# A change to a kernel

A Trainium2 kernel in raw Bass. Each change is traced through the code before it is run; then its result is given, and at the end why.

## The inputs

From the reference program:

~~~python
kernel_name = 'mk_decoder_preln_d1_seqx_r4_80fc40'
~~~

The reference program's inputs, by name, type and shape:

~~~text
x: float32 [8, 256, 512]
ctx_512: float32 [8, 256, 128]
L0_attn_Wq: float32 [512, 512]
L0_attn_Wkv: float32 [512, 256]
L0_attn_Wo: float32 [512, 512]
L0_attn_bo: float32 [512]
L0_ffn_gate_w: float32 [32, 512]
L0_ffn_gate_bias: float32 [32]
L0_ffn_w1: float32 [32, 512, 256]
L0_ffn_w2: float32 [32, 256, 512]
L0_ffn_w3: float32 [32, 512, 256]
L0_ffn_shared_gate: float32 [512, 512]
L0_ffn_shared_up: float32 [512, 512]
L0_ffn_shared_down: float32 [512, 512]
~~~

## The kernel

This version passes the check below. Parts that the changes do not touch are left out, as marked.

~~~python
import numpy as np
import concourse.bass as bass
from concourse import mybir
from contextlib import ExitStack
F32 = mybir.dt.float32
F32R = mybir.dt.float32r
BF16 = mybir.dt.bfloat16
U32 = mybir.dt.uint32
ALU = mybir.AluOpType
ACT = mybir.ActivationFunctionType
AX = mybir.AxisListType
P = 128
B, S, D = 8, 256, 512
N = B * S
NT = N // P
DC = D // P
H, KVH, HD = 16, 4, 32
REP = H // KVH
GLOB = 64
SQ = S - GLOB
XH, XKV, XD = 32, 8, 16
XREP = XH // XKV
NE, TOPK, F, CAP = 32, 4, 256, 128
GRP = 4
EPG = NE // GRP
EPS = 1e-5
NEG = -1e30
SPLIT_ROWS = 3 * HD
ALIBI_ROWS = 4
SHIFT_ROWS = 2
XSPLIT_ROWS = 6 * XD
EU = 10
FETCH = 14
YR = 6
RING = 6
XRING = 3
PIECES = B * 6
POOLED = 26
FIRST_PIECE = {2: 0, 3: 2, 4: 6, 5: 10, 6: 14, 7: 18, 8: 22}
PIECE_SLOTS = 8
ABSENT = 65535
def piece(i):
    return i // 6, i % 6 < 4, i % 6 if i % 6 < 4 else i % 6 - 4
def hiddens_before(i):
    return i // 6 * 4 + min(i % 6, 4)
def downs_before(i):
    return i // 6 * 2 + max(i % 6 - 4, 0)
def _round_bits(a, bits):
    a = np.asarray(a, np.float64)
    m, e = np.frexp(a)
    return np.ldexp(np.rint(m * 2.0 ** bits) / 2.0 ** bits, e).astype(np.float32)
def constants():
    p = np.arange(P)
    upper = np.where(p[None, :] > p[:, None], 0.0, NEG).astype(np.float32)
    masks = np.stack([np.tile(upper, (1, 4)), np.tile(upper.T, (1, 4))], 1)
# ... lines 56 to 70 left out
    iota = np.tile(np.arange(NE, dtype=np.float32), (P, 1))
    small = np.concatenate([np.tile(first, (P, 1)), iota], 1)
# ... lines 73 to 77 left out
def build(nc, x, ctx, wq, wkv, wo, bo, gw, gb, w1, w2, w3, sg, su, sd,
          c_masks, c_mats, c_qrows, c_krows, c_small, c_token, c_slots, out):
    st = ExitStack()
    def sb(name, shape, dt=F32):
        return st.enter_context(nc.sbuf_tensor(name, shape, dt))
    def ps(name, cols):
        return st.enter_context(nc.psum_tensor(name, [P, cols], F32))
    def sem(name):
        return st.enter_context(nc.semaphore(name))
    def dram(name, shape, dt=F32):
        return nc.dram_tensor(name, shape, dt, kind="Internal").ap()
    with st:
# ... lines 90 to 107 left out
        ARENA = 35328
        arena = sb("arena", [P, ARENA + XRING * DC * S])
        xt3 = arena[:, ARENA:].rearrange("p (b c n) -> p b c n", b=XRING, c=DC)
        top = [0]
        def place(cols, dt=F32):
            a = arena[:, top[0]:top[0] + cols]
            top[0] += cols
            assert top[0] <= ARENA, top[0]
            if dt is not F32:
                a = a.bitcast(dt)
            return a
        wq_s = place(DC * D).rearrange("p (c n) -> p c n", c=DC)
        wkv_s = place(DC * 2 * P).rearrange("p (c n) -> p c n", c=DC)
        wo_s = place(DC * D).rearrange("p (c n) -> p c n", c=DC)
        xn1, xn2 = place(2 * D), place(2 * D)
        xt_at = top[0]
        xt = place(DC * S).rearrange("p (c n) -> p c n", c=DC)
        ctx_s = place(2 * P)
        cwb = place(S)
        dg = place(2 * P)
        kh, kl = place(S, dt=F32R), place(S, dt=F32R)
        fetch_at = top[0]
        vt = place(S)
        vs = place(3 * P).rearrange("p (s n) -> p s n", s=3)
        at = place(DC * S).rearrange("p (c n) -> p c n", c=DC)
        xn3_at = top[0]
        xn3 = place(2 * D)
        ox_at = top[0]
        qf = place(DC * SQ).rearrange("p (c n) -> p c n", c=DC)
        qh = place(DC * SQ, dt=F32R).rearrange("p (c n) -> p c n", c=DC)
        ql = place(DC * SQ, dt=F32R).rearrange("p (c n) -> p c n", c=DC)
        ox = arena[:, ox_at:ox_at + XKV * S]
        xr_at = top[0]
        xr = place(DC * S)
        xp = [place(DC * S // 2, dt=BF16) for _ in range(3)]
        kr = place(S)
        kp = [place(S // 2, dt=BF16) for _ in range(3)]
        qxs_at = top[0]
        qxs = place(XH * S // 2, dt=BF16).rearrange("p (h n) -> p h n", h=XH)
        kxs = [place(XKV * S // 2, dt=BF16).rearrange("p (h n) -> p h n", h=XKV) for _ in range(2)]
        vx = place(2 * XKV * 2 * XD).rearrange("p (t h c) -> p t h c", t=2, h=XKV)
        ex_at = top[0]
        ex = [place(512) for _ in range(4)]
        e4 = [arena[:, a:a + 512] for a in (xt_at, xt_at + 512, xr_at, xr_at + 512)]
        tmp, junk_at = place(D), top[0]
        junk = place(D)
        sg_at = top[0]
        sg_s = place(DC * D).rearrange("p (c n) -> p c n", c=DC)
        su_s = place(DC * D).rearrange("p (c n) -> p c n", c=DC)
        sd_s = place(DC * D).rearrange("p (c n) -> p c n", c=DC)
        ht_at = top[0]
        ht_sh = place(DC * S).rearrange("p (c n) -> p c n", c=DC)
        th_sh = place(S)
        gate_sh, up_sh = place(S), place(S)
        down_sh = arena[:, top[0] - 2 * S:top[0]]
        assert top[0] == ARENA, top[0]
        nxh, nxl = ([sb(f"{n}{h}", [XH // 2, S], BF16) for h in range(2)] for n in ("nxh", "nxl"))
        nmx = sb("nmx", [H, SQ])
# ... lines 166 to 173 left out
        rx = sb("rx", [P, XH])
# ... lines 175 to 190 left out
        tot = sb("tot", [P, 2])
        slot_u = sb("slot_u", [P, 2 * TOPK], U32)
        sdat = sb("sdat", [P, 2 * TOPK, 2], U32)
        def view(src, at_, cols):
            return src[:, at_:at_ + cols]
        WCOLS = 3 * DC * F
        homes = ([(arena, r * WCOLS) for r in range(3)] + [(arena, xr_at)]
                 + [(arena, qxs_at + r * WCOLS) for r in range(3)] + [(arena, sg_at + r * WCOLS) for r in range(2)]
                 + [(arena, ARENA)])
        assert len(homes) == EU and WCOLS <= XRING * DC * S and 3 * WCOLS <= fetch_at and xr_at + WCOLS <= qxs_at
        assert qxs_at + 3 * WCOLS <= junk_at and sg_at + 2 * WCOLS <= ht_at
        h13 = [view(src, at_, 2 * DC * F).rearrange("p (a c f) -> p a c f", a=2, c=DC) for src, at_ in homes]
        h2 = [view(src, at_ + 2 * DC * F, 2 * D).rearrange("p (c n) -> p c n", c=2) for src, at_ in homes]
        xgt = [view(arena, xn3_at + r * D, D).rearrange("p (c n) -> p c n", c=DC) for r in range(2)]
        th_e = [view(arena, junk_at + r * F, F) for r in range(2)]
        he = [view(arena, ht_at + DC * S + r * F, F) for r in range(2)]
        hte = [view(arena, ht_at + r * 2 * P, 2 * P).rearrange("p (c n) -> p c n", c=2) for r in range(2)]
        ye = ([view(arena, ox_at + r * D, D) for r in range(4)] + [view(res, (2 * 4 + r) * D, D) for r in range(2)])
        fetched = ([view(arena, fetch_at + r * D, D) for r in range(3)]
                   + [view(res, (2 * 2 + r) * D, D) for r in range(4)] + [view(arena, ht_at + 4 * P, D)]
                   + [view(res, (2 * slot_ + t) * D, D) for slot_ in (5, 0, 1) for t in range(2)])
        assert len(fetched) == FETCH and len(ye) == YR and 4 * D <= xr_at - ox_at and fetch_at + 3 * D <= xn3_at
        iw = sb("iw", [P, NE * 2], U32)
        half_ids = sb("half_ids", [P, 2, NE], U32)
        pt, qa, qx, va, vb = ps("pt", 1024), ps("qa", 1024), ps("qx", 1024), ps("va", 512), ps("vb", 512)
        abank = [qa[:, 0:512], qa[:, 512:1024]]
        xbank = [qx[:, 0:512], qx[:, 512:1024]]
        quad = abank + xbank
        duo = [qa, qx]
        piece_bank = [pt[:, 512:1024], abank[0], pt[:, 512:1024], va[:, :]]
        xo_bank = [va[:, :], va[:, :], pt[:, :]]
        names = """mats_in const_in ident_ready const_moved const_ready clear x_in x1_in wkv_in wq_in w_in shared_in ctx_in
            ln1_stats ln2_stats ln3_stats ln1_rstd ln2_rstd ln3_rstd ln1_shift ln3_shift xn1 xn2 xn3 abs_sum diag x_t xt_ready cw_t
            cwb_ready k_t k_split vt_ready v_t v_ready q_t q_scaled q_hi q_split
            bo_added ks_in qs_in s_unit s_max m_t m_rows shift_in st_unit e_ready pv_done at_ready
            wo_done c_t c_hi c_rem c_mid c_split vx_ready kxs_in n_t n_hi n_rem n_mid n_split
            qxs1_in qxs2_in xs_unit x_max xm_t x_rows xshift1_in xshift2_in xst_unit xe_ready xpv_done ox_ready xo_t x2
            xnd_out t3_t xt3_ready g_t th_ready chosen dve iw_in
            pos_t slot_ready sdat_ready half_ids init_out sc_out
            sh_gu sh_th sh_free sh_sig sh_ga sh_h sh_down sh_added
# ... lines 231 to 238 left out
        def tile(b, t, n=1):
            at_ = b % RING * (2 * D) + t * D
            return res[:, at_:at_ + n * D]
        def bank_of(i):
            if i >= POOLED:
                return abank[0] if i % 2 else pt[:, 512:1024]
            k = max(k for k in FIRST_PIECE if FIRST_PIECE[k] <= i)
            return piece_bank[i - FIRST_PIECE[k] + (2 if k == 2 else 0)]
        def wait_evicted(engine, i):
            if i < POOLED:
                engine.wait_ge(s["sh_free"], i + 1)
            elif piece(i)[1]:
                engine.wait_ge(s["sh_h"], hiddens_before(i) + 1)
            else:
                engine.wait_ge(s["sh_added"], downs_before(i) + 1)
        def pieces_ending(k, v):
            at_ = v - (16 if k == 2 else 0)
            if k in FIRST_PIECE and at_ >= 0 and at_ % PIECE_SLOTS == PIECE_SLOTS - 1:
                return [FIRST_PIECE[k] + at_ // PIECE_SLOTS]
            return []
        def pipelined(engine):
            def run(body):
                body(0, a=True, x=False, g=False, n=True)
                body(1, a=True, x=True, g=False, n=True)
                for k in range(2, B - 1):
                    body(k, a=True, x=True, g=True, n=True)
                body(B - 1, a=True, x=True, g=True, n=False)
                body(B, a=False, x=True, g=True, n=False)
                body(B + 1, a=False, x=False, g=True, n=False)
            return run
        wait_register = {}
        def hold(engine, semaphore, count):
            if isinstance(count, int):
                engine.wait_ge(semaphore, count)
                return
            if engine.engine not in wait_register:
                wait_register[engine.engine] = engine.alloc_register("wait_count")
            engine.reg_mov(wait_register[engine.engine], count)
            engine.wait_ge(s["const_ready"], 1)
            engine.wait_ge(semaphore, wait_register[engine.engine])
        AT_QUERY = (-1, -1, -1, 1)
        AT_CONTEXT, AT_THIRD, AT_LOGITS, AT_TANH = 7, (11, 13), (20, 21), 22
        AT_SELF = (17, 18, 19, 21, 22, 24, 25, 27)
        AT_HALF, AT_ROWS = 17, 29
        AT_SLOTS = (7, 15, 23, 31)
        STEPS = {v: [v] for v in range(26)} | {30: [26], 31: [27]}
        HELD = [[28, 29], [30, 31]]
        LEAD = 5
        AT_OUT, AT_NORM, AT_FIRST = 20, 26, 25
        XU = 32
        XW = XU // 2
        AU = 8
        Q_ROWS = ((0, 0, "n_hi"), (1, 0, "n_hi"), (4, 0, "n_hi"), (2, 1, "n_mid"), (3, 1, "n_mid"), (5, 2, "n_split"))
        XHH = XH // 2
        def query_half(engine, half, m, part):
            engine.dma_start(qxs[m:XSPLIT_ROWS:6, half * XHH:half * XHH + XHH],
                             xp[part][:, half * 2 * S:half * 2 * S + 2 * S]).then_inc(s[f"qxs{half + 1}_in"], 16)
        def query_at(h):
            c, h8 = h // 8, h % 8
            return c // 2 * XHH + h8 * 2 + c % 2
        @block.sync
        def _(sp):
            def go(dst, src, signal):
                sp.dma_start(dst, src).then_inc(s[signal], 16)
            rows = x.rearrange("b (u p) d -> p (b u) d", p=P)
            out_rows = out.rearrange("b (u p) d -> p (b u) d", p=P)
            def tokens(b):
                return tile(b, 0, 2).rearrange("p (t d) -> p t d", t=2)
            def gate_or_up_in(e, a):
                sp.dma_start(h13[e % EU][:, a], (w1, w3)[a][e].rearrange("(c p) f -> p c f", c=DC)
                             ).then_inc(wg_in[e % EU], 16)
            def down_in(e):
                sp.dma_start(h2[e % EU], w2[e].rearrange("(c p) d -> p c d", c=2)).then_inc(wg_in[e % EU], 16)
            def expert_in(e):
                for a in range(2):
                    gate_or_up_in(e, a)
                down_in(e)
# ... lines 316 to 327 left out
            def later_loads():
                go(wo_s, wo.rearrange("(c p) n -> p c n", p=P), "w_in")
                go(tokens(1), rows[:, 2:4], "x1_in")
                go(gw_s[:], gw.rearrange("(c p) n -> p c n", p=P), "w_in")
                for b in range(2, RING):
                    go(tokens(b), rows[:, 2 * b:2 * b + 2], "x_in")
                go(slot_table, c_slots, "init_out")
                sp.wait_ge(s["const_moved"], 1)
                for dst, src in ((sg_s, sg), (su_s, su), (sd_s, sd)):
                    go(dst, src.rearrange("(c p) n -> p c n", p=P), "shared_in")
            @pipelined(sp)
            def _(k, a, x, g, n):
# ... lines 340 to 355 left out
                if a:
                    sp.wait_ge(s["c_split"], k + 1)
                    if k >= 2:
                        sp.wait_ge(s["xst_unit"], k * XU - XU)
                    for m, part in enumerate((0, 1, 0, 1, 2, 0)):
                        go(kxs[k % 2][m:XSPLIT_ROWS:6], kp[part], "kxs_in")
# ... lines 362 to 364 left out
                if k == B:
                    sp.wait_ge(s["n_t"], B)
                    sp.wait_ge(s["vx_ready"], B)
                    sp.wait_ge(s["kxs_in"], B * 96)
                    sp.wait_ge(s["qxs1_in"], B * 96)
                    sp.wait_ge(s["qxs2_in"], B * 96)
                    sp.wait_ge(s["st_unit"], B * AU)
                    for e in range(4):
                        expert_in(e)
                def row_half(half):
                    heads = slice(half * XHH, half * XHH + XHH)
                    sp.wait_ge(s["x_rows"], k * 2 - 1 + half)
                    go(qxs[96:97, heads], nxh[half][:], f"xshift{half + 1}_in")
                    go(qxs[97:98, heads], nxl[half][:], f"xshift{half + 1}_in")
                if x:
                    row_half(0)
# ... lines 381 to 388 left out
                if a:
                    if x:
                        sp.wait_ge(s["xst_unit"], k * XU - XU // 2)
                    for m, part, signal in Q_ROWS:
                        sp.wait_ge(s[signal], k + 1)
                        query_half(sp, 0, m, part)
                    if x:
                        sp.wait_ge(s["xst_unit"], k * XU)
                    for m, part, _ in Q_ROWS[:3]:
                        query_half(sp, 1, m, part)
            sp.wait_ge(s["xpv_done"], B * XW)
            sp.wait_ge(s["x2"], B * 3)
            for e in range(4, 7):
                expert_in(e)
            for b in range(POOLED // 6, B):
                sp.wait_ge(s["sh_added"], b * 2 + 2)
                sp.dma_start(out_rows[:, b * 2:b * 2 + 2], tokens(b)).then_inc(final_out[b], 16)
            for e in range(7, EU):
                expert_in(e)
            for e in range(EU, NE + 1):
                if e < NE:
                    sp.wait_ge(s["up_done"], e - EU + 1)
# ... lines 411 to 418 left out
        def _(pool):
            def norm_scale(n, count):
                pool.wait_ge(s[f"ln{n}_stats"], count)
                nc.gpsimd.tensor_tensor(stats[n][2][:], stats[n][1][:, :, 1], power[:], ALU.pow
                                        ).then_inc(s[f"ln{n}_rstd"], 1)
            def norm_shift(n, count):
                hold(pool, s[f"ln{n}_rstd"], count)
                nc.gpsimd.tensor_tensor(shift[n][:], shift[n][:], stats[n][2][:], ALU.mult
                                        ).then_inc(s[f"ln{n}_shift"], 1)
# ... lines 428 to 430 left out
            nc.gpsimd.memset(seen[:], 0.0)
            nc.gpsimd.memset(vx, 1.0).then_inc(s["const_ready"], 1)
            pool.wait_ge(s["const_ready"], 1)
            norm_scale(1, 1)
# ... lines 435 to 440 left out
            def shared_out(i):
                b, up, m = piece(i)
                pool.wait_ge(s["sh_free"], i + 1)
                if up:
                    n = hiddens_before(i)
                    nc.gpsimd.tensor_scalar(th_sh, th_sh, 1.0, None, ALU.add).then_inc(s["sh_sig"], 1)
                    pool.wait_ge(s["sh_sig"], n + 1)
                    nc.gpsimd.tensor_tensor(th_sh, th_sh, gate_sh, ALU.mult).then_inc(s["sh_ga"], 1)
                    pool.wait_ge(s["sh_ga"], n + 1)
                    if m == 0:
                        pool.wait_ge(s["sh_down"], b * 2)
                    nc.gpsimd.tensor_tensor(ht_sh[:, m, :], th_sh, up_sh, ALU.mult).then_inc(s["sh_h"], 1)
                else:
                    nc.gpsimd.tensor_tensor(tile(b, m), tile(b, m), down_sh, ALU.add).then_inc(s["sh_added"], 1)
# ... lines 455 to 503 left out
            pool.wait_ge(s["sc_out"], B * 2 * TOPK * 16)
            pool.wait_ge(s["xnd_out"], B * 16)
            pool.wait_ge(s["ks_in"], B * 96)
            pool.wait_ge(s["x2"], B * 3)
# ... lines 508 to 512 left out
            def fetch(e):
                if e >= FETCH:
                    pool.wait_ge(s["xe_t"], e - FETCH + 1)
                nc.gpsimd.indirect_dma_start(
                    fetched[e % FETCH], None, xnd, bass.IndirectOffsetOnAxis(ap=ids[:, e, 0:1], axis=0),
                    bounds_check=N - 1, oob_is_err=False).then_inc(fetch_in[e % FETCH], 16)
            pool.wait_ge(s["wo_done"], B * 2)
            for e in range(3):
# ... lines 521 to 550 left out
        def _(act):
            def copy(dst, src, signal, func=ACT.Copy, **kw):
                nc.scalar.activation(dst, src, func, **kw).then_inc(s[signal], 1)
            def norm_apply(n, b, dst):
                act.wait_ge(s[f"ln{n}_shift"], b + 1)
                for t in range(2):
                    op = nc.scalar.activation(dst[:, t * D:t * D + D], tile(b, t), ACT.Identity,
                                              bias=shift[n][:, t:t + 1], scale=stats[n][2][:, t:t + 1])
                op.then_inc(s[f"xn{n}"], 1)
            def token_sums(b, part=None):
                for p in range(3) if part is None else [part]:
                    if p == 0:
                        act.wait_ge(s["xn1"], b + 1)
                    if p < 2:
                        copy(junk, xn1[:, p * D:p * D + D], "abs_sum", ACT.Abs, accum_out=asum[:, p:p + 1])
                        act.wait_ge(s["abs_sum"], b * 3 + p + 1)
                    else:
                        copy(asum[:], asum[:], "abs_sum", ACT.Exp, scale=-1.0)
# ... lines 569 to 583 left out
            def shared_copies(i):
                b, up, m = piece(i)
                bank = bank_of(i)
                if up:
                    n = hiddens_before(i)
                    act.wait_ge(s["sh_gu"], n + 1)
                    act.wait_ge(s["sh_h"], n)
                    act.wait_ge(s["sh_added"], downs_before(i))
                    nc.scalar.activation(th_sh, bank[:, 0:S], ACT.Tanh, scale=0.5)
                    nc.scalar.activation(gate_sh, bank[:, 0:S], ACT.Copy, scale=0.5)
                    copy(up_sh, bank[:, S:2 * S], "sh_free")
                else:
                    act.wait_ge(s["sh_down"], downs_before(i) + 1)
                    act.wait_ge(s["sh_h"], hiddens_before(i))
                    act.wait_ge(s["sh_added"], downs_before(i))
                    copy(down_sh, bank, "sh_free")
            def shared_tanh(i):
                if piece(i)[1]:
                    n = hiddens_before(i)
                    act.wait_ge(s["sh_gu"], n + 1)
                    act.wait_ge(s["sh_h"], n)
                    copy(th_sh, bank_of(i)[:, 0:S], "sh_th", ACT.Tanh, scale=0.5)
            @pipelined(act)
            def _(k, a, x, g, n):
                if a:
                    act.wait_ge(s["cw_t"], k + 1)
                    copy(cwb, qa[:, 0:S], "cwb_ready", scale=float(HD) ** -0.5)
                    act.wait_ge(s["k_t"], k + 1)
                    act.wait_ge(s["ks_in"], k * 96)
                    nc.scalar.activation(kh, va[:, 0:S], ACT.Copy)
                    copy(vt, va[:, S:2 * S], "vt_ready")
                    act.wait_ge(s["q_scaled"], k + 1)
                    copy(qh, qf, "q_hi")
                if g:
                    if k > 2:
                        act.wait_ge(s["xnd_out"], k * 16 - 32)
                    if not x:
                        shared_tanh(POOLED + 1)
                    norm_apply(3, k - 2, xn3)
                def third_out(t):
                    act.wait_ge(s["t3_t"], 2 * k - 3 + t)
                    if k - 2 >= XRING:
                        act.wait_ge(s["sh_gu"], (k - 1 - XRING) * DC)
                    copy(xt3[:, (k - 2) % XRING, :, t * P:t * P + P],
                         pt[:, 0:512].rearrange("p (c n) -> p c n", c=DC), "xt3_ready")
                for v in range(XU):
                    if a and v == AT_CONTEXT - 3:
                        act.wait_ge(s["v_t"], k + 1)
                        copy(vs, va[:, 0:3 * P].rearrange("p (s n) -> p s n", s=3), "v_ready")
                    if a and v == AT_CONTEXT + 1:
                        act.wait_ge(s["c_t"], k + 1)
                        copy(kp[0], va[:, 0:S], "c_hi")
                    if a and v == AT_CONTEXT + 3:
                        act.wait_ge(s["c_rem"], k + 1)
                        copy(kp[1], kr, "c_mid")
                    if g and v in AT_THIRD:
                        if not x and v == AT_THIRD[1]:
                            shared_tanh(POOLED + 4)
                        third_out(AT_THIRD.index(v))
                    if g and v == AT_TANH:
                        if not x:
                            shared_tanh(POOLED + 5)
                        act.wait_ge(s["g_t"], k - 1)
                        copy(sc[:], vb[:, S:S + 2 * NE].rearrange("p (t e) -> p t e", t=2), "th_ready", ACT.Tanh,
                             scale=0.5)
                        if not x:
                            shared_tanh(POOLED + 6)
                            shared_tanh(POOLED + 7)
                    if v < XU - 1:
                        for i in pieces_ending(k, v):
                            shared_copies(i)
                def cross(v):
                    act.wait_ge(s["xst_unit"], k * XU - XU + v + 1)
                    if v >= 4:
                        act.wait_ge(s["xpv_done"], k * XW - XW + (v - 4) // 2 + 1)
                    copy(ex[v % 4], xbank[v % 2], "xe_ready", ACT.Exp, scale=float(XD) ** -0.5)
                    if v % 8 == 1 and v > 8:
                        pair_out(v // 8 - 1)
                def pair_out(pair):
                    act.wait_ge(s["xpv_done"], k * XW - XW + pair * 4 + 4)
                    copy(ox[:, pair * 512:pair * 512 + 512], vb[:, :], "ox_ready")
                def tokens_out():
                    act.wait_ge(s["x_t"], k + 2)
                    copy(xt, qa[:].rearrange("p (c n) -> p c n", c=DC), "xt_ready")
                if x:
                    for v in range(LEAD):
                        cross(v)
                        if v == 2:
                            for i in pieces_ending(k, XU - 1):
                                shared_copies(i)
                    if not a:
# ... lines 675 to 701 left out
                if a:
                    if x:
                        act.wait_ge(s["xst_unit"], k * XU)
                    for m, part, signal in Q_ROWS[3:]:
                        act.wait_ge(s[signal], k + 1)
# ... lines 707 to 710 left out
            def expert_tokens(e):
                act.wait_ge(s["xe_t"], e + 1)
                if e >= 2:
                    act.wait_ge(s["up_done"], e - 1)
                copy(xgt[e % 2], pt[:, 0:D].rearrange("p (c n) -> p c n", c=DC), "xe_tr")
            for i in range(POOLED + 10, PIECES):
                shared_tanh(i)
            act.wait_ge(s["t3_t"], B * 2)
            act.wait_ge(s["xnd_out"], B * 16)
            act.wait_ge(s["x2"], B * 3)
            expert_tokens(0)
# ... lines 722 to 733 left out
        def _(dve):
            v_ = nc.vector
            chain = {"base": 0, "n": 0}
            def link(ins):
                chain["n"] += 1
                ins.then_inc(s["dve"], 1)
                hold(dve, s["dve"], chain["base"] + chain["n"])
            def norm_tile(n, b, t):
                return v_.bn_stats(stats[n][0][:, t, :], tile(b, t))
            def norm_stats(n):
                bnst, mv, _ = stats[n]
                for t in range(2):
                    op = v_.bn_aggr(mv[:, t, :], bnst[:, t, :])
                link(op)
                if n != 2:
                    v_.tensor_scalar(shift[n][:], mv[:, :, 0], -1.0, None, ALU.mult)
                v_.tensor_scalar(mv[:, :, 1], mv[:, :, 1], EPS, None, ALU.add).then_inc(s[f"ln{n}_stats"], 1)
            def norm_apply(n, b, dst):
                _, mv, rstd = stats[n]
                dve.wait_ge(s[f"ln{n}_rstd"], b + 1)
                for t in range(2):
                    by_dim = dst[:, t * D:t * D + D].rearrange("p (c d h) -> p c h d", c=DC, d=XD)
                    op = v_.tensor_scalar(by_dim, tile(b, t).rearrange("p (c h d) -> p c h d", c=DC, d=XD),
                                          mv[:, t, 0:1], rstd[:, t:t + 1], ALU.subtract, ALU.mult)
                op.then_inc(s[f"xn{n}"], 1)
            def token_weights(b):
                dve.wait_ge(s["abs_sum"], b * 3 + 3)
                link(v_.tensor_scalar(asum[:], asum[:], 1.0, None, ALU.add))
                link(v_.reciprocal(asum[:], asum[:]))
                for t in range(2):
                    op = v_.tensor_scalar(dg[:, t * P:t * P + P], ident[:], asum[:, t:t + 1], None, ALU.mult)
                op.then_inc(s["diag"], 1)
# ... lines 766 to 842 left out
            def _(k, a, x, g, n):
# ... lines 844 to 847 left out
                def queries():
                    dve.wait_ge(s["q_t"], k + 1)
                    dve.wait_ge(s["cwb_ready"], k + 1)
                    v_.tensor_tensor(qf, qa[:].rearrange("p (c n) -> p c n", c=DC)[:, :, 0:SQ],
                                     cwb[:, GLOB:S].unsqueeze(1).broadcast_to([P, DC, SQ]), ALU.mult
                                     ).then_inc(s["q_scaled"], 1)
                def context_rem():
                    dve.wait_ge(s["c_hi"], k + 1)
                    v_.tensor_tensor(kr, va[:, 0:S], kp[0], ALU.subtract).then_inc(s["c_rem"], 1)
                def self_max(u):
                    q, blk = u // 2, u % 2
                    dve.wait_ge(s["s_unit"], k * AU + u + 1)
                    v_.reduce_max(mx[:, blk * H + q * 4:blk * H + q * 4 + 4],
                                  abank[1 - u % 2].rearrange("p (h n) -> p h n", h=4), AX.X).then_inc(s["s_max"], 1)
                def self_rows():
                    dve.wait_ge(s["m_t"], k + 1)
                    dve.wait_ge(s["shift_in"], k * 32)
                    link(v_.tensor_scalar(nmx[:, 0:P], pt[0:H, 0:P], -1.0, None, ALU.mult))
                    link(v_.scalar_tensor_tensor(nmx[:, P - GLOB:P], pt[0:H, 256:256 + GLOB], -1.0,
                                                 nmx[:, P - GLOB:P], ALU.mult, ALU.min))
                    link(v_.tensor_scalar(nmx[:, P:SQ], pt[0:H, 256 + GLOB:256 + P], -1.0, None, ALU.mult))
                    link(v_.tensor_copy(nmh[:], nmx[:]))
                    v_.tensor_tensor(nml[:], nmx[:], nmh[:].bitcast(F32), ALU.subtract).then_inc(s["m_rows"], 1)
                def choice_free():
                    dve.wait_ge(s["th_ready"], k - 1)
                    hold(dve, s["pos_t"], k - 2)
                def cross_rows(half):
                    dve.wait_ge(s["xm_t"], k * 2 - 1 + half)
                    dve.wait_ge(s[f"xshift{half + 1}_in"], k * 32 - 32)
                    rows = (vb, pt)[half][0:XHH, 0:S]
                    link(v_.tensor_scalar(nxh[half][:], rows, -1.0, None, ALU.mult))
                    v_.scalar_tensor_tensor(nxl[half][:], rows, -1.0, nxh[half][:], ALU.mult, ALU.subtract
                                            ).then_inc(s["x_rows"], 1)
                if x:
                    for v in range(XU):
                        kv, t, half = v // 4, v // 2 % 2, v % 2
                        dve.wait_ge(s["xs_unit"], k * XU - XU + v + 1)
                        col = t * XH + query_at(kv * 4 + half * 2)
                        v_.reduce_max(mxx[:, col:col + 3:2], xbank[v % 2].rearrange("p (h n) -> p h n", h=2), AX.X
# ... lines 887 to 931 left out
                if a:
# ... lines 933 to 953 left out
                        link(v_.tensor_tensor(tile(k, t), tile(k, t), qa[:, t * D:t * D + D], ALU.add))
                        op = norm_tile(2, k, t)
                    link(op)
                    norm_stats(2)
                    if n:
                        token_weights(k + 1)
                    norm_apply(2, k, xn2)
                def cross_out(w):
                    tiles, half = (1, 0) if w < 2 else (2, 1)
                    dve.wait_ge(s["xo_t"], k * 3 - 3 + w + 1)
                    o = xo_bank[w].rearrange("p (h c) -> p h c", c=2 * XD)
                    heads = tiles * (XH // 2)
                    link(v_.reciprocal(rx[:, 0:heads], o[:, :, XD]))
                    link(v_.tensor_tensor(tmp[:, 0:heads * XD].rearrange("p (h c) -> p h c", c=XD), o[:, :, 0:XD],
                                          rx[:, 0:heads].unsqueeze(2).broadcast_to([P, heads, XD]), ALU.mult))
                    cols = tile(k - 1, w % 2, tiles).rearrange(
                        "p (t d) -> p t d", d=D)[:, :, half * (D // 2):half * (D // 2) + D // 2]
                    v_.tensor_tensor(cols, cols, tmp[:, 0:heads * XD].rearrange("p (t d) -> p t d", t=tiles), ALU.add
                                     ).then_inc(s["x2"], 1)
                    hold(dve, s["x2"], k * 3 - 3 + w + 1)
                if x:
                    cross_out(0)
                    cross_out(1)
                if a:
                    dve.wait_ge(s["n_t"], k + 1)
                    v_.tensor_copy(xp[0], pt[:]).then_inc(s["n_hi"], 1)
                    dve.wait_ge(s["n_hi"], k + 1)
# ... lines 981 to 992 left out
            def weigh_out(e):
                dve.wait_ge(s["down_done"], e + 1)
                if e == 4:
                    dve.wait_ge(final_out[4], 16)
                if e >= YR:
                    for side in y_out:
                        dve.wait_ge(side, (e - YR + 1) * 16)
                v_.tensor_scalar(ye[e % YR], xbank[0], iw[:, e * 2 + 1:e * 2 + 2].bitcast(F32), None, ALU.mult
                                 ).then_inc(s["y_ready"], 1)
            for i in range(POOLED + 10, PIECES):
                shared_out(i)
            for e in range(NE):
# ... lines 1005 to 1010 left out
                v_.scalar_tensor_tensor(he[e % 2], th_e[e % 2], 0.5, abank[e % 2][:, F:2 * F], ALU.mult,
                                        ALU.mult).then_inc(s["h_done"], 1)
                if e > 0:
                    weigh_out(e - 1)
            weigh_out(NE - 1)
        @block.tensor
        def _(pe):
            mm, tr = nc.tensor.matmul, nc.tensor.transpose
            def transpose_norm(src, dst, signal, tiles=(0, 1)):
                for t in tiles:
                    for c in range(DC):
                        op = tr(dst[:, c * S + t * P:c * S + t * P + P], src[:, t * D + c * P:t * D + c * P + P],
                                ident[:])
                if 1 in tiles:
                    op.then_inc(s[signal], 1)
# ... lines 1026 to 1029 left out
            def keep_busy(count):
                for _ in range(count):
                    mm(xbank[0], ident[:], wq_s[:, 0, :], start=True, stop=True)
# ... lines 1033 to 1072 left out
            def _(k, a, x, g, n):
# ... lines 1074 to 1092 left out
                def third_norm(t):
                    if t == 0:
                        pe.wait_ge(s["xn3"], k - 1)
                        pe.wait_ge(s["x2"], k * 3 - 3)
                    else:
                        pe.wait_ge(s["xt3_ready"], 2 * k - 3)
                    for c in range(DC):
                        op = tr(pt[:, c * P:c * P + P], xn3[:, t * D + c * P:t * D + c * P + P], ident[:])
                    op.then_inc(s["t3_t"], 1)
                def logits(t):
                    pe.wait_ge(s["xt3_ready"], 2 * k - 3 + t)
                    if t == 0:
                        pe.wait_ge(s["ox_ready"], k * 4 - 4)
                        if x:
                            pe.wait_ge(s["x_rows"], k * 2 - 1)
                    for c in range(DC):
                        op = mm(vb[:, S + t * NE:S + t * NE + NE], xt3[:, (k - 2) % XRING, c, t * P:t * P + P],
                                gw_s[:, c, :], start=c == 0, stop=c == DC - 1)
                    if t == 1:
                        op.then_inc(s["g_t"], 1)
                def queries(ch):
                    if ch == 0:
                        pe.wait_ge(s["cwb_ready"], k + 1)
                        if k == 0:
                            pe.wait_ge(s["wq_in"], 16)
                    for c in range(DC):
                        op = mm(qa[:, ch * S:ch * S + SQ], wq_s[:, c, ch * P:ch * P + P], xt[:, c, GLOB:S],
                                start=c == 0, stop=c == DC - 1)
                    if ch == DC - 1:
                        op.then_inc(s["q_t"], 1)
                def values():
                    pe.wait_ge(s["vt_ready"], k + 1)
                    pe.wait_ge(s["k_split"], k + 1)
                    for m, t0 in enumerate((0, P, GLOB)):
                        op = tr(va[:, m * P:m * P + P], vt[:, t0:t0 + P], ident[:])
                    op.then_inc(s["v_t"], 1)
                def context():
                    pe.wait_ge(s["v_ready"], k + 1)
                    pe.wait_ge(s["ctx_in"], k * 16 + 16)
                    for t in range(2):
                        op = tr(va[:, t * P:t * P + P], ctx_s[:, t * P:t * P + P], ident[:])
                    op.then_inc(s["c_t"], 1)
# ... lines 1135 to 1151 left out
                def self_maxima():
                    pe.wait_ge(s["s_max"], k * AU + AU)
                    tr(pt[0:H, 0:P], mx[:, 0:H], ident[:])
                    tr(pt[0:H, 256:256 + P], mx[:, H:2 * H], ident[:]).then_inc(s["m_t"], 1)
                def cross_maxima(half):
                    pe.wait_ge(s["x_max"], k * XU - XU + half * 16 + 16)
                    if half == 0:
                        pe.wait_ge(s["ox_ready"], k * 4 - 4)
                    if g and half == 1:
                        pe.wait_ge(s["th_ready"], k - 1)
                    if a and half == 1:
                        pe.wait_ge(s["m_rows"], k + 1)
                    for t in range(2):
                        op = tr((vb, pt)[half][0:XHH, t * P:t * P + P], mxx[:, t * XH + half * XHH:t * XH + half * XHH + XHH],
                                ident[:])
                    op.then_inc(s["xm_t"], 1)
                def shared_slot(n_):
                    at_ = n_ - (16 if k == 2 else 0)
                    if k not in FIRST_PIECE or at_ < 0:
                        return
                    if a and at_ == PIECE_SLOTS:
                        pe.wait_ge(s["q_scaled"], k + 1)
                    if a and n_ == 3 * PIECE_SLOTS:
                        pe.wait_ge(s["c_rem"], k + 1)
                    if n_ == 0:
                        pe.wait_ge(s["x2"], k * 3 - 3)
                    shared_step(FIRST_PIECE[k] + at_ // PIECE_SLOTS, at_ % PIECE_SLOTS)
                if x:
# ... lines 1180 to 1187 left out
                    for v in range(XU):
# ... lines 1189 to 1191 left out
                        if v >= 2:
                            pe.wait_ge(s["x_max"], k * XU - XU + v - 1)
                        for h in range(2):
                            op = mm(xbank[v % 2][:, h * S:h * S + S],
# ... lines 1196 to 1240 left out
                    keep_busy(4)
                    for u in range(AU):
                        self_scores(u)
                    self_maxima()
                    keep_busy(5)
                def xkeyed(v):
                    kv, t, half = v // 4, v // 2 % 2, v % 2
                    if v >= 2:
                        pe.wait_ge(s["xe_ready"], k * XU - XU + v - 1)
                    h = query_at(kv * 4 + half * 2)
                    mm(xbank[v % 2], kxs[1 - k % 2][0:XSPLIT_ROWS + SHIFT_ROWS, kv, t * P:t * P + P],
                       qxs[0:XSPLIT_ROWS + SHIFT_ROWS, h:h + 3:2, :], start=True, stop=True).then_inc(s["xst_unit"], 1)
                def xweigh(w):
                    kv, t = w // 2, w % 2
                    pe.wait_ge(s["xe_ready"], k * XU - XU + 2 * w + 2)
                    if w >= 4 and w % 4 == 0:
                        pe.wait_ge(s["ox_ready"], k * 4 - 4 + w // 4)
                    for g4 in range(XREP):
                        at_ = g4 * 32
                        op = mm(vb[at_:at_ + 32, kv % 2 * S:kv % 2 * S + S], vx[:, t, kv, :],
                                ex[(2 * w + g4 // 2) % 4][:, g4 % 2 * S:g4 % 2 * S + S], start=t == 0, stop=t == 1,
                                tile_position=(0, at_))
                    op.then_inc(s["xpv_done"], 1)
                def cross(v):
                    if v == XU // 2:
                        pe.wait_ge(s["xshift2_in"], k * 32)
                    xkeyed(v)
                    if v >= 3 and v % 2 == 1:
                        xweigh((v - 3) // 2)
                def keyed(u):
                    q, blk = u // 2, u % 2
                    if u >= 2:
                        pe.wait_ge(s["e_ready"], k * AU + u - 1)
                    rows = SPLIT_ROWS + ALIBI_ROWS + SHIFT_ROWS
                    mm(abank[u % 2], identb[:], masks[:, 1 - blk, :], start=True, stop=False)
                    mm(abank[u % 2], ks[0:rows, blk, q, :], qs[0:rows, q * 4:q * 4 + 4, blk * GLOB:blk * GLOB + P],
                       start=False, stop=True).then_inc(s["st_unit"], 1)
                def weigh(q):
# ... lines 1279 to 1303 left out
                def project(t):
                    for q in range(DC):
                        op = mm(qa[:, t * D:t * D + D], at[:, q, t * P:t * P + P], wo_s[:, q, :],
                                start=q == 0, stop=q == DC - 1)
                    op.then_inc(s["wo_done"], 1)
                def cross_back(w):
                    half = w // 2
                    pe.wait_ge(s["ox_ready"], k * 4 - 4 + 2 * half + 2)
                    if w == 1:
                        pe.wait_ge(s["x2"], k * 3 - 3 + w)
                    for i, t in enumerate((w,) if w < 2 else (0, 1)):
                        for m in range(4):
                            at_, kv = i * 512 + m * P, half * 4 + m
                            op = tr(xo_bank[w][:, at_:at_ + P], ox[:, kv * S + t * P:kv * S + t * P + P], ident[:])
                    op.then_inc(s["xo_t"], 1)
                if x:
# ... lines 1320 to 1323 left out
                    for v in range(LEAD):
                        for n_ in HELD[v] if v < len(HELD) else ():
                            shared_slot(n_)
                        if v < 2:
                            pe.wait_ge(s["x_max"], k * XU - 1 + v)
                        cross(v)
                        if v == 1:
# ... lines 1331 to 1362 left out
                if x:
                    for v in range(done + 7, XU):
# ... lines 1365 to 1369 left out
                        if a and v == AT_NORM:
                            pe.wait_ge(s["xn2"], k + 1)
                            transpose_norm(xn2, pt, "n_t")
                        if n and v == AT_FIRST:
# ... lines 1374 to 1377 left out
                elif a:
# ... lines 1379 to 1381 left out
                    keep_busy(3)
                    pe.wait_ge(s["xn2"], k + 1)
                    transpose_norm(xn2, pt, "n_t")
                if g:
# ... lines 1386 to 1403 left out
            def bring(e):
                pe.wait_ge(fetch_in[e % FETCH], e // FETCH * 16 + 16)
                if e > 0:
                    pe.wait_ge(s["xe_tr"], e)
                rows = fetched[e % FETCH].rearrange("p (c n) -> p c n", c=DC)
                for c in range(DC):
                    op = tr(pt[:, c * P:c * P + P], rows[:, c, :], ident[:])
                op.then_inc(s["xe_t"], 1)
            def down(e):
                pe.wait_ge(s["ht_ready"], e + 1)
                if e > 0:
                    pe.wait_ge(s["y_ready"], e)
                for c in range(2):
                    op = mm(xbank[0], hte[e % 2][:, c, :], h2[e % EU][:, c, :], start=c == 0, stop=c == 1)
                op.then_inc(s["down_done"], 1)
# ... lines 1419 to 1441 left out
_INS = ["x", "ctx_512", "L0_attn_Wq", "L0_attn_Wkv", "L0_attn_Wo", "L0_attn_bo", "L0_ffn_gate_w", "L0_ffn_gate_bias",
        "L0_ffn_w1", "L0_ffn_w2", "L0_ffn_w3", "L0_ffn_shared_gate", "L0_ffn_shared_up", "L0_ffn_shared_down"]
def kernel(**inputs):
# ... lines 1445 to 1459 left out
    for name, a in given.items():
        a = _np.ascontiguousarray(a)
        arrays[f"in_{name}"] = a
        args.append(nc.dram_tensor(f"in_{name}", a.shape, _mybir.dt.from_np(a.dtype), kind="ExternalInput").ap())
    o = nc.dram_tensor("out_0", (B, S, D), _mybir.dt.float32, kind="ExternalOutput").ap()
# ... lines 1465 to 1468 left out
~~~

## The check

Each version is built for the chip and then run in the instruction-level simulator with its race detector on. The run must end, and the outputs must be finite and agree with the reference within bounds. A version can fail by a data race, a semaphore race, a deadlock, NaN or inf, wrong values, a read of memory that it has not written, or a refusal by the build. The simulator fills memory that was never written with NaN and refuses most reads of bytes that still belong to an earlier tile. The race detector takes semaphore waits and drains, with what follows from them, as order. Queue order serves between TensorE's matmuls and transposes, except in the row-tile case below; on another engine it does not order a compute instruction's write after an earlier compute instruction's read, whatever the distance. It also counts as data races, when nothing orders them, two engines on one PSUM bank and 32-partition quadrant, reads included; two matmuls from different row tiles of one tiling mode into one bank and quadrant; and two Pool instructions in which different Q7 cores both read or both write the same 16 partitions, the cores being counted from each operand's start partition. A wait on an engine's compute instruction covers its earlier compute instructions. Most reads of SBUF or PSUM bytes last written under another tensor's name are refused, padding included.

## Change 1, to the kernel above

~~~diff
--- before.py
+++ after.py
@@ -34,6 +34,7 @@
 YR = 6
 RING = 6
 XRING = 3
+EXRING = 6
 PIECES = B * 6
 POOLED = 26
 FIRST_PIECE = {2: 0, 3: 2, 4: 6, 5: 10, 6: 14, 7: 18, 8: 22}
@@ -130,8 +131,7 @@
         vt = place(S)
         vs = place(3 * P).rearrange("p (s n) -> p s n", s=3)
         at = place(DC * S).rearrange("p (c n) -> p c n", c=DC)
-        xn3_at = top[0]
-        xn3 = place(2 * D)
+        xn3 = xn2
         ox_at = top[0]
         qf = place(DC * SQ).rearrange("p (c n) -> p c n", c=DC)
         qh = place(DC * SQ, dt=F32R).rearrange("p (c n) -> p c n", c=DC)
@@ -147,7 +147,8 @@
         kxs = [place(XKV * S // 2, dt=BF16).rearrange("p (h n) -> p h n", h=XKV) for _ in range(2)]
         vx = place(2 * XKV * 2 * XD).rearrange("p (t h c) -> p t h c", t=2, h=XKV)
         ex_at = top[0]
-        ex = [place(512) for _ in range(4)]
+        ex = [place(512) for _ in range(EXRING)]
+        xgt_at = top[0] - 512
         e4 = [arena[:, a:a + 512] for a in (xt_at, xt_at + 512, xr_at, xr_at + 512)]
         tmp, junk_at = place(D), top[0]
         junk = place(D)
@@ -198,10 +199,10 @@
                  + [(arena, qxs_at + r * WCOLS) for r in range(3)] + [(arena, sg_at + r * WCOLS) for r in range(2)]
                  + [(arena, ARENA)])
         assert len(homes) == EU and WCOLS <= XRING * DC * S and 3 * WCOLS <= fetch_at and xr_at + WCOLS <= qxs_at
-        assert qxs_at + 3 * WCOLS <= junk_at and sg_at + 2 * WCOLS <= ht_at
+        assert qxs_at + 3 * WCOLS <= xgt_at and xgt_at + 2 * D <= junk_at and sg_at + 2 * WCOLS <= ht_at
         h13 = [view(src, at_, 2 * DC * F).rearrange("p (a c f) -> p a c f", a=2, c=DC) for src, at_ in homes]
         h2 = [view(src, at_ + 2 * DC * F, 2 * D).rearrange("p (c n) -> p c n", c=2) for src, at_ in homes]
-        xgt = [view(arena, xn3_at + r * D, D).rearrange("p (c n) -> p c n", c=DC) for r in range(2)]
+        xgt = [view(arena, xgt_at + r * D, D).rearrange("p (c n) -> p c n", c=DC) for r in range(2)]
         th_e = [view(arena, junk_at + r * F, F) for r in range(2)]
         he = [view(arena, ht_at + DC * S + r * F, F) for r in range(2)]
         hte = [view(arena, ht_at + r * 2 * P, 2 * P).rearrange("p (c n) -> p c n", c=2) for r in range(2)]
@@ -209,7 +210,7 @@
         fetched = ([view(arena, fetch_at + r * D, D) for r in range(3)]
                    + [view(res, (2 * 2 + r) * D, D) for r in range(4)] + [view(arena, ht_at + 4 * P, D)]
                    + [view(res, (2 * slot_ + t) * D, D) for slot_ in (5, 0, 1) for t in range(2)])
-        assert len(fetched) == FETCH and len(ye) == YR and 4 * D <= xr_at - ox_at and fetch_at + 3 * D <= xn3_at
+        assert len(fetched) == FETCH and len(ye) == YR and 4 * D <= xr_at - ox_at and fetch_at + 3 * D <= ox_at
         iw = sb("iw", [P, NE * 2], U32)
         half_ids = sb("half_ids", [P, 2, NE], U32)
         pt, qa, qx, va, vb = ps("pt", 1024), ps("qa", 1024), ps("qx", 1024), ps("va", 512), ps("vb", 512)
@@ -286,7 +287,7 @@
         LEAD = 5
         AT_OUT, AT_NORM, AT_FIRST = 20, 26, 25
         XU = 32
-        XW = XU // 2
+        XW = XU // 4
         AU = 8
         Q_ROWS = ((0, 0, "n_hi"), (1, 0, "n_hi"), (4, 0, "n_hi"), (2, 1, "n_mid"), (3, 1, "n_mid"), (5, 2, "n_split"))
         XHH = XH // 2
@@ -619,6 +620,7 @@
                         act.wait_ge(s["xnd_out"], k * 16 - 32)
                     if not x:
                         shared_tanh(POOLED + 1)
+                    act.wait_ge(s["n_t"], min(k, B))
                     norm_apply(3, k - 2, xn3)
                 def third_out(t):
                     act.wait_ge(s["t3_t"], 2 * k - 3 + t)
@@ -654,13 +656,13 @@
                             shared_copies(i)
                 def cross(v):
                     act.wait_ge(s["xst_unit"], k * XU - XU + v + 1)
-                    if v >= 4:
-                        act.wait_ge(s["xpv_done"], k * XW - XW + (v - 4) // 2 + 1)
-                    copy(ex[v % 4], xbank[v % 2], "xe_ready", ACT.Exp, scale=float(XD) ** -0.5)
-                    if v % 8 == 1 and v > 8:
+                    if v >= EXRING:
+                        act.wait_ge(s["xpv_done"], k * XW - XW + (v - EXRING) // 4 + 1)
+                    copy(ex[v % EXRING], xbank[v % 2], "xe_ready", ACT.Exp, scale=float(XD) ** -0.5)
+                    if v % 8 == 3 and v > 8:
                         pair_out(v // 8 - 1)
                 def pair_out(pair):
-                    act.wait_ge(s["xpv_done"], k * XW - XW + pair * 4 + 4)
+                    act.wait_ge(s["xpv_done"], k * XW - XW + pair * 2 + 2)
                     copy(ox[:, pair * 512:pair * 512 + 512], vb[:, :], "ox_ready")
                 def tokens_out():
                     act.wait_ge(s["x_t"], k + 2)
@@ -957,6 +959,9 @@
                     norm_stats(2)
                     if n:
                         token_weights(k + 1)
+                    if g:
+                        dve.wait_ge(s["t3_t"], 2 * k - 2)
+                        dve.wait_ge(s["xnd_out"], k * 16 - 16)
                     norm_apply(2, k, xn2)
                 def cross_out(w):
                     tiles, half = (1, 0) if w < 2 else (2, 1)
@@ -964,8 +969,13 @@
                     o = xo_bank[w].rearrange("p (h c) -> p h c", c=2 * XD)
                     heads = tiles * (XH // 2)
                     link(v_.reciprocal(rx[:, 0:heads], o[:, :, XD]))
-                    link(v_.tensor_tensor(tmp[:, 0:heads * XD].rearrange("p (h c) -> p h c", c=XD), o[:, :, 0:XD],
-                                          rx[:, 0:heads].unsqueeze(2).broadcast_to([P, heads, XD]), ALU.mult))
+                    for b in range(2):
+                        op = v_.tensor_tensor(
+                            tmp[:, 0:heads * XD].rearrange("p (a f b c) -> p a f b c", f=4, b=2, c=XD)[:, :, :, b],
+                            o.rearrange("p (a b f) c -> p a b f c", b=2, f=4)[:, :, b, :, 0:XD],
+                            rx[:, 0:heads].rearrange("p (a b f) -> p a b f", b=2, f=4)[:, :, b].unsqueeze(3)
+                            .broadcast_to([P, tiles * 2, 4, XD]), ALU.mult)
+                    link(op)
                     cols = tile(k - 1, w % 2, tiles).rearrange(
                         "p (t d) -> p t d", d=D)[:, :, half * (D // 2):half * (D // 2) + D // 2]
                     v_.tensor_tensor(cols, cols, tmp[:, 0:heads * XD].rearrange("p (t d) -> p t d", t=tiles), ALU.add
@@ -1244,29 +1254,28 @@
                     self_maxima()
                     keep_busy(5)
                 def xkeyed(v):
-                    kv, t, half = v // 4, v // 2 % 2, v % 2
+                    kv, t, half = v // 8 * 2 + v // 2 % 2, v // 4 % 2, v % 2
                     if v >= 2:
                         pe.wait_ge(s["xe_ready"], k * XU - XU + v - 1)
                     h = query_at(kv * 4 + half * 2)
                     mm(xbank[v % 2], kxs[1 - k % 2][0:XSPLIT_ROWS + SHIFT_ROWS, kv, t * P:t * P + P],
                        qxs[0:XSPLIT_ROWS + SHIFT_ROWS, h:h + 3:2, :], start=True, stop=True).then_inc(s["xst_unit"], 1)
                 def xweigh(w):
-                    kv, t = w // 2, w % 2
-                    pe.wait_ge(s["xe_ready"], k * XU - XU + 2 * w + 2)
-                    if w >= 4 and w % 4 == 0:
-                        pe.wait_ge(s["ox_ready"], k * 4 - 4 + w // 4)
-                    for g4 in range(XREP):
+                    pair, t = w // 2, w % 2
+                    pe.wait_ge(s["xe_ready"], k * XU - XU + 4 * w + 4)
+                    if w >= 2 and t == 0:
+                        pe.wait_ge(s["ox_ready"], k * 4 - 4 + pair)
+                    for g4 in range(4):
                         at_ = g4 * 32
-                        op = mm(vb[at_:at_ + 32, kv % 2 * S:kv % 2 * S + S], vx[:, t, kv, :],
-                                ex[(2 * w + g4 // 2) % 4][:, g4 % 2 * S:g4 % 2 * S + S], start=t == 0, stop=t == 1,
-                                tile_position=(0, at_))
+                        op = mm(vb[at_:at_ + 32, :], vx[:, t, pair * 2 + g4 // 2, :], ex[(4 * w + g4) % EXRING],
+                                start=t == 0, stop=t == 1, tile_position=(0, at_))
                     op.then_inc(s["xpv_done"], 1)
                 def cross(v):
                     if v == XU // 2:
                         pe.wait_ge(s["xshift2_in"], k * 32)
                     xkeyed(v)
-                    if v >= 3 and v % 2 == 1:
-                        xweigh((v - 3) // 2)
+                    if v >= 5 and v % 4 == 1:
+                        xweigh((v - 5) // 4)
                 def keyed(u):
                     q, blk = u // 2, u % 2
                     if u >= 2:
~~~

### Trace

1. Hunks in order.
- `EXRING = 6`: a new constant.
- `xn3 = xn2`: the third norm's [P,1024] buffer becomes the second norm's, and `xn3_at` goes.
- `ex` grows from 4 to 6 slots, and `xgt_at = top[0] - 512`.
- The home asserts use `xgt_at`, `xgt` moves there, and the `fetched` assert uses `ox_at`.
- `XW` goes from 16 to 8, which changes `xpv_done` counts.
- ACT: a new `n_t` wait before `norm_apply(3, ...)`; `cross` and `pair_out` are re-counted.
- DVE: new waits on `t3_t` and `xnd_out` before `norm_apply(2, k, xn2)`; `cross_out` multiplies in two instructions with a permuted head order.
- PE: `xkeyed`, `xweigh` and `cross` are regrouped, and each `vb` matmul is 512 columns wide.

2. Arena offsets, in fp32 columns.
- wq 0-2048, wkv to 3072, wo to 5120, xn1 to 6144, xn2 to 7168, xt to 8192, ctx 8448, cwb 8704, dg 8960, kh/kl 9472 (`fetch_at`).
- vt 9728, vs 10112, at 11136 (`ox_at`), qf/qh/ql 13440 (`xr_at`), xr 14464, xp 16000, kr 16256, kp 16640 (`qxs_at`).
- With XH = 32, qxs takes 4096, to 20736. Then kxs 22784, vx 23296, ex 26368, tmp 26880 (`junk_at`), junk 27392, sg/su/sd 33536 (`ht_at`), ht 34560, th 34816, gate/up 35328.
- The total equals `ARENA`, so `assert top[0] == ARENA` holds.

3. Do the asserts hold?
- `qxs_at + 9216` = 25856 = `xgt_at`, and `xgt_at + 1024` = 26880 = `junk_at`.
- 27392 + 6144 = 33536, 9216 <= 9472, 13440 + 3072 = 16512 <= 16640, 2048 <= 2304, and 11008 <= 11136.
- All hold, so the build is not stopped here.

4. `xgt[0]` lies on `ex[5]` and `xgt[1]` on `tmp`. Can a late reader of either survive? `expert_tokens(0)` comes after `act.wait_ge(s["x2"], B * 3)`. `x2` is raised by the last `cross_out`, which follows the last `xweigh` and reads `tmp` itself. Closed by that wait.

5. Ring of `ex`, by hand.
- PE issues `xweigh(w)` in `cross(4w+5)`: w=0 at v=5, w=1 at v=9, w=6 at v=29.
- ACT at v=6 overwrites `ex[0]` and waits for `xpv_done` +1 (w0). v=9 overwrites `ex[3]`, also w0. v=10 overwrites `ex[4]` and waits for +2. v=31 waits for (25//4)+1 = 7, which is w6.
- Every required w was issued at or before PE's v-1, so no cycle forms.
- `pair_out(0)` at v=11 waits for 2. w=2, in `cross(13)`, waits for its `ox_ready`. w=6 waits for `pair_out(2)`, issued at v=27.
- The closing `xweigh` and `pair_out(3)` are in lines left out.

6. Do the matmuls stay legal? Each output is 32 partitions by 512 fp32, one bank of `vb`. All have K=128 and only column tiles differ. `start=t == 0` clears a quadrant whose old pair was evicted under `ox_ready`. This closes.

7. Head order.
- Unit v = 4w+g4 has kv = pair*2 + g4//2, half = g4%2 and column half j, so the head is pair*8 + g4*2 + j.
- `ox` block m of a half is (pair, j), so after the transpose `o` is indexed (a=pair, b=j, f=g4).
- `tmp` is written as `(a f b c)`, which restores head order. For w=2, tiles=2 gives a=4 over `pt`'s 1024 columns.
- Shapes match at [P, 2*tiles, 4, 16], three free dimensions. The Trainium skill's VectorE operand page gives tensor_tensor three 3-D patterns, and the partition count travels separately. `link(op)` waits on the second multiply, which covers the first. Values hold.

8. `xn3 = xn2`, between the two norms.
- ACT in iteration k waits `act.wait_ge(s["n_t"], min(k, B))`, so PE has read xn2 of batch k-1.
- DVE waits for `t3_t` >= 2k-2, both third-norm transposes of iteration k, and for `xnd_out` >= 16(k-1), the store of batch k-2. For k=2 these are 2 and 16; for k=7, 12 and 96.
- `third_norm` belongs to the g work, and its `t3_t` does not need this iteration's xn2. The `xnd_out` issue is in lines left out. The two norms themselves are ordered.

9. Who else owns columns 6144-7168? `homes` begins `[(arena, r * WCOLS) for r in range(3)]` with WCOLS = 3072, so `homes[2]` starts at 6144. `h13[2]` covers 6144-8192, and its a=0 half is exactly 6144-7168, all of xn2 and hence all of the new xn3. The old xn3, at 11136, was outside every home.

10. When is home 2 filled? SP at `if k == B` waits for `n_t` B, `vx_ready` B, `kxs_in`, `qxs1_in`, `qxs2_in` and `st_unit` B*AU, then runs `for e in range(4): expert_in(e)`. None of those six waits covers xn3. They match the last use of xn2 as second-norm buffer, batch 7 in iteration 7. Yet ACT still runs `norm_apply(3, 6, xn3)` at k=8 and `norm_apply(3, 7, xn3)` at k=9.

11. Is there any order between them? ACT before these writes waits for `n_t` 8, `xnd_out` (96 at k=8, 112 at k=9) and `ln3_shift`. It never waits for `wg_in[2]`. SP's loads precede everything SP does for k=9, and need no xn3 of batch 7. Could an omitted SP line order them? The load is printed inside iteration 8, whereas batch 7's xn3 needs `x2` from `cross_out` of that iteration. That chain reaches `xbank` scores and `row_half(0)`, which SP issues only after the expert loads. Issue is not completion, though. So the `w1[2]` DMA write and PE's `third_norm` read at k=8 have nothing between them.

12. Finding: SP's DMA of expert 2's gate weights into 6144-7168 and PE's `third_norm` reads of xn3 at k=8 touch the same bytes unordered. Expert 2's gate weights would also be replaced by normalized tokens, giving wrong values, but the detector meets the conflict first. The conflict does not depend on timing, since no semaphore chain joins the load and PE's reads at k=8.

13. Forecast: the regrouped attention and the space sums hold. The run should stop on a data race in the arena, between the home 2 weight load and the aliased third-norm buffer. Wrong values would be the later consequence.

Verdict before the run: it fails with a data race (chance of passing: 4 in 100).

### Result

The version failed with a data race.

~~~text
RaceCondition: Single-core race (core 0)
READ(arena) without proper synchronization with prior op WRITE(arena) that updates wg_in2 to 16, but this READ only waited on wg_in2 >= 0. The prior op is SDMA packets on HWDGE queue of SP (qSPDynamicHW) engines 0,1,2,3,4,5,6,7,8,9,10,11,12,13,14,15 (#281 on engine 0).
Prior Instruction I-495 :  SP DMACopy out=[dt.float32@arena_set+6144:[[38400, 128], [256, 4], [1, 256]]] in=[dt.float32@in_L0_ffn_w1_set+262144:[[256, 128], [32768, 4], [1, 256]]] queue=qSPDynamicHW mode=Copy oob_is_err=True cce_op=AluOpType.bypass single_packet=False ant_dge_precooked=True  update:S[wg_in2]+=16
Current Instruction I-10057 :  PE Matmult wait:S[x2]>=21 out=[dt.float32@pt_set:[[1024, 128], [1, 128]]] in=[dt.float32@ident_set:[[128, 128], [1, 128]], dt.float32@arena_set+6144:[[38400, 128], [1, 128]]] start_tensor_calc=True stop_tensor_calc=True is_transpose=True tile_size=(128, 128) tile_position=(0, 0) 
~~~

## Trying a fix

Steps 9 to 12 found this fault: the gate load of expert 2 (I-495, `wg_in2`) writes arena columns from 6144, and the third-norm transpose I-10057, waiting only for `x2` >= 21 in iteration 8, reads them. A repair must hold that load until `t3_t` and `xnd_out` are final.

~~~diff
--- before.py
+++ after.py
@@ -371,5 +371,5 @@
                     sp.wait_ge(s["qxs2_in"], B * 96)
                     sp.wait_ge(s["st_unit"], B * AU)
-                    for e in range(4):
+                    for e in (0, 1, 3):
                         expert_in(e)
                 def row_half(half):
@@ -402,4 +402,7 @@
             for e in range(4, 7):
                 expert_in(e)
+            sp.wait_ge(s["t3_t"], B * 2)
+            sp.wait_ge(s["xnd_out"], B * 16)
+            expert_in(2)
             for b in range(POOLED // 6, B):
                 sp.wait_ge(s["sh_added"], b * 2 + 2)
~~~

`t3_t` at 16 covers ACT's last xn3 writes and PE's reads; `xnd_out` at 128 covers the stores. Homes 0, 1 and 3 lie outside 6144-7168. Each home has its own `wg_in`, so the changed load order keeps the counts. The new waits precede the final stores, but the third norm of batch 7 should need none of those. The remaining risk is a second fault in the expert phase, where `xgt` has moved onto `ex[5]` and `tmp`, or in left-out lines. Chance of passing: 85 in 100.

The patched version passed the check.

The run confirms that no race is left on xn3; the version was not run on a chip. The patch cures the fault but gives up expert 2's early load, more than needed: only its gate part, 1024 of the home's 3072 columns, lies on xn3. "must hold that load" is too strong, since xn3 or that home could move. "waiting only for `x2`" is false: `third_norm(0)` first has `pe.wait_ge(s["xn3"], k - 1)`. Neither new wait was tested alone.

## Why change 1 failed

The deciding rule is the check's: a DMA's write and an engine's access to the same bytes need semaphore waits or drains, with what follows from them, between them. The Trainium skill's architecture page also calls unsynchronised access to the same memory a real hazard.

Before the change xn3 lay outside every home. The second-norm buffer, which did share its columns with a home, was protected by `n_t` >= B.

A chip could be harmed (not run): if the load lands before an xn3 write, the tokens destroy the gate weights; if it lands between an xn3 write and the last read of it, the weights destroy live tokens.

The trace in hindsight. The forecast was right. Step 9 decided it by placing `homes[2]` on all of xn2, and step 10 showed that the six SP waits miss xn3. Recounted and upheld: the arena offsets up to 35328, the assert sums, the `ex` ring waits 1, 1, 2 and 7, the head order, and `xnd_out` 96 and 112.

The message settles step 11's doubt whether an unseen SP line orders the pair, at least for PE's batch 6 read. It names that read, not ACT's write. The closing `xweigh` and `pair_out(3)` in step 5, and the `xnd_out` store in steps 8 and 11, rested on left-out lines. The patched version keeps the regrouped attention and the shared buffer, and passes.

To carry over. When a buffer is aliased onto another to save space, check every other region laid over the new address, such as weight prefetch homes. Their waits must cover the last use under every name that the bytes now have, not only the old one.
